# A change to a kernel

A Trainium2 kernel in Tile for eight cores. Each change is traced through the code before it is run; then its result is given, and at the end why.

## The inputs

From the reference program:

~~~python
kernel_name = 'mk_audio_tower_d1_tok_audfeat768_r4_da238d'
~~~

The reference program's inputs, by name, type and shape, before any split over the cores:

~~~text
x: bfloat16 [64, 256, 192]
L0_tok_W_w: bfloat16 [192, 192]
L0_tok_W_b: bfloat16 [192]
L0_tok_b: bfloat16 [192]
L0_tok_V_w: bfloat16 [1, 192]
L0_tok_V_b: bfloat16 [1]
L0_tok_P_w: bfloat16 [192, 192]
L0_tok_P_b: bfloat16 [192]
L0_attn_basis_w: bfloat16 [64, 192]
L0_attn_core: bfloat16 [64, 64]
L0_attn_head_residual: bfloat16 [12, 64, 64]
L0_attn_value_w: bfloat16 [192, 192]
L0_attn_value_b: bfloat16 [192]
L0_ffn_gate_weight: bfloat16 [8, 192]
L0_ffn_gate_bias: bfloat16 [8]
L0_ffn_w1: bfloat16 [8, 128, 192]
L0_ffn_w2: bfloat16 [8, 192, 128]
L0_ffn_w3: bfloat16 [8, 128, 192]
L0_ffn_sw1: bfloat16 [128, 192]
L0_ffn_sw2: bfloat16 [192, 128]
L0_ffn_sw3: bfloat16 [128, 192]
~~~

## The kernel

This version passes the check below.

~~~python
import concourse.bass as bass
import concourse.tile as tile
from concourse import mybir
from concourse.libnrt import (
    PhysicalAddress,
    get_dma_mask_from_physical,
    logical_to_physical_core_id,
)
F32 = mybir.dt.float32
BF = mybir.dt.bfloat16
FH = mybir.dt.float16
AF = mybir.ActivationFunctionType
OP = mybir.AluOpType
AX = mybir.AxisListType
NB = 8
P = 127
D = 192
NH = 12
E = 9
EPS = 1e-5
def input_shard_spec():
    every = ("core_a", "core_b", "hbm")
    return {
        "x": (every, None, None),
        "L0_ffn_w1": (every, None, None),
        "L0_ffn_w3": (every, None, None),
        "L0_ffn_w2": (every, None, None),
    }
def _gather_route(arm):
    me = arm.logical % 8
    dst = logical_to_physical_core_id(arm.logical - me, arm.node_id_4, trn_type="TRN2")
    src = logical_to_physical_core_id(arm.logical, arm.node_id_4, trn_type="TRN2")
    pa = PhysicalAddress.from_phys(dst)
    return me, pa.rid, pa.pnc, get_dma_mask_from_physical(src, dst)
def kernel(tc, ins, outs):
    nc = tc.nc
    out = outs[0][:]
    ins = {k: v[:] for k, v in ins.items()}
    with (
        tc.tile_pool(name="const", bufs=1) as cp,
        tc.tile_pool(name="work", bufs=2) as wp,
        tc.tile_pool(name="small", bufs=3) as sp,
        tc.tile_pool(name="ps", bufs=1, space=bass.MemoryType.PSUM) as ps,
    ):
        _body(tc, nc, ins, out, cp, wp, sp, ps)
def _body(tc, nc, ins, out, cp, wp, sp, ps):
    V, S, G, T, SY = nc.vector, nc.scalar, nc.gpsimd, nc.tensor, nc.sync
    nbufs = {"s": 4, "c": 2, "m": 2}
    def small(tag, dtype=F32):
        return ps.tile([128, 512] if dtype == F32 else [128, 1024], dtype, name=tag, tag=tag, bufs=nbufs[tag])
    x = ins["x"]
    xt = cp.tile([128, NB, 2, D], BF, name="xt")
    xs = cp.tile([128, NB, 2, D], BF, name="xs")
    W1 = cp.tile([128, 192], BF, name="W1")
    W1x = cp.tile([128, 192], BF, name="W1x")
    W2z = cp.tile([128, 192], BF, name="W2z")
    W2y = cp.tile([128, 192], BF, name="W2y")
    BDn = cp.tile([128, 128], BF, name="BDn")
    Ww = ins["L0_tok_W_w"]
    ident = cp.tile([128, 128], BF, name="ident")
    G.memset(ident[:], 0.0)
    G.affine_select(out=ident[:], in_=ident[:], compare_op=OP.not_equal, fill=1.0, base=0,
                    pattern=[[-1, 128]], channel_multiplier=1)
    idh = cp.tile([128, 128], FH, name="idh")
    G.tensor_copy(out=idh[:], in_=ident[:])
    V.memset(W2z[64:128, :], 0.0)
    V.memset(W2y[0:64, :], 0.0)
    S.dma_start(out=W1[:], in_=Ww[0:128, :])
    S.dma_start(out=W2z[0:64, :], in_=Ww[128:192, :])
    for b0, n in ((0, 2), (2, 2), (4, 4)):
        if b0 == 4:
            SY.dma_start(out=W2y[64:128, :], in_=Ww[128:192, :])
        SY.dma_start(out=xt[:, b0:b0 + n], in_=x[b0:b0 + n].rearrange("b (j l) f -> j b l f", l=2))
    vec = cp.tile([128, 2, 3], BF, name="vec")
    srcs = (ins["L0_tok_W_b"], ins["L0_tok_b"], ins["L0_tok_V_w"][0])
    for k in range(3):
        S.dma_start(out=vec[:, 0, k:k + 1], in_=srcs[k][0:128].unsqueeze(1))
    for k in range(3):
        for l in range(2):
            G.dma_start(out=vec[64 * l:64 * l + 64, 1, k:k + 1], in_=srcs[k][128:192].unsqueeze(1))
    vb_bc = cp.tile([128, 1], BF, name="vbb")
    G.dma_start(out=vb_bc[:], in_=ins["L0_tok_V_b"].partition_broadcast(128))
    bas = cp.tile([64, D], BF, name="bas")
    SY.dma_start(out=bas[:], in_=ins["L0_attn_basis_w"][:, :])
    val = cp.tile([96, 2, D], BF, name="val")
    SY.dma_start(out=val[:], in_=ins["L0_attn_value_w"].rearrange("(c p) f -> p c f", p=96))
    Paug = cp.tile([96, 2, 193], BF, name="Paug")
    SY.dma_start(out=Paug[:, :, 0:192], in_=ins["L0_tok_P_w"].rearrange("(c p) f -> p c f", p=96))
    SY.dma_start(out=Paug[:, :, 192:193], in_=ins["L0_tok_P_b"].rearrange("(c p one) -> p c one", p=96, one=1))
    core = cp.tile([128, 64], BF, name="core")
    hr = cp.tile([128, NH, 64], BF, name="hr")
    for u in range(2):
        SY.dma_start(out=core[64 * u:64 * u + 64, :], in_=ins["L0_attn_core"][:, :])
        SY.dma_start(out=hr[64 * u:64 * u + 64], in_=ins["L0_attn_head_residual"].rearrange("h r s -> r h s"))
    for h in range(2):
        b0 = 4 * h
        SY.dma_start(out=xs[0:P, b0:b0 + 4],
                     in_=x[b0:b0 + 4, 2:256, :].rearrange("b (j l) f -> j b l f", l=2))
    vbias = cp.tile([128, D], BF, name="vbias")
    SY.dma_start(out=vbias[:], in_=ins["L0_attn_value_b"].partition_broadcast(128))
    gw = cp.tile([8, D], BF, name="gw")
    SY.dma_start(out=gw[:], in_=ins["L0_ffn_gate_weight"][:, :])
    gbias = cp.tile([128, 8], BF, name="gbias")
    SY.dma_start(out=gbias[:], in_=ins["L0_ffn_gate_bias"].partition_broadcast(128))
    w13 = cp.tile([128, 2, 2, D], BF, name="w13")
    w2n = cp.tile([96, 2, 2, 128], BF, name="w2n")
    for k, (n1, n3, n2) in enumerate((("L0_ffn_w1", "L0_ffn_w3", "L0_ffn_w2"), ("L0_ffn_sw1", "L0_ffn_sw3", "L0_ffn_sw2"))):
        a1, a3, a2 = ((ins[n][0] if k == 0 else ins[n]) for n in (n1, n3, n2))
        SY.dma_start(out=w13[:, k, 0, :], in_=a1)
        SY.dma_start(out=w13[:, k, 1, :], in_=a3)
        SY.dma_start(out=w2n[:, k], in_=a2.rearrange("(c p) i -> p c i", p=96))
    WT = cp.tile([128, 6, 128], BF, name="WT")
    WA, WB, BD = WT[:, 0:3], WT[:, 3:5], WT[:, 5]
    biasT = cp.tile([128, 2], F32, name="biasT")
    Vc = cp.tile([128, 3], BF, name="Vc")
    warm = cp.tile([128, 512], BF, name="warm")
    def fill(n, tag="m"):
        wps = small(tag)
        for _ in range(n):
            T.matmul(wps[:], lhsT=warm[:, 0:128], rhs=warm[:], start=True, stop=True, skip_group_check=True)
    def prep_tok():
        V.memset(warm[:], 0.0)
        fill(8)
        V.memset(W1x[:], 0.0)
        V.memset(BDn[:], 0.0)
        V.memset(Vc[:], 0.0)
        V.tensor_copy(out=W1x[:, 64:128], in_=W1[:, 128:192])
    def prep_w():
        pw = small("m", BF)
        V.tensor_copy(out=BDn[0:64, 0:64], in_=W2z[0:64, 128:192])
        V.tensor_copy(out=BDn[64:128, 64:128], in_=W2y[64:128, 128:192])
        fill(1)
        for k, m in enumerate((W1[:, 0:128], W2z[:, 0:128], W2y[:, 0:128], W1x[:, 64:192], W1x[:, 0:128], BDn[:])):
            T.transpose(pw[:, 128 * k:128 * k + 128], m, ident[:])
        V.tensor_copy(out=WT[:].rearrange("p a n -> p (a n)"), in_=pw[:, 0:768])
    def prep_vec():
        V.tensor_tensor(out=biasT[:], in0=vec[:, :, 0], in1=vec[:, :, 1], op=OP.add)
    def prep_vc():
        V.tensor_copy(out=Vc[:, 0:1], in_=vec[:, 0, 2:3])
        for l in range(2):
            V.tensor_copy(out=Vc[64 * l:64 * l + 64, 1 + l:2 + l], in_=vec[64 * l:64 * l + 64, 1, 2:3])
    xTa = cp.tile([128, 2, 2, 512], BF, name="xTa")
    xTb = cp.tile([128, 2, 512], BF, name="xTb")
    A1 = cp.tile([128, 2, 2, 512], BF, name="A1")
    A2 = cp.tile([128, 2, 512], BF, name="A2")
    w = cp.tile([128, NB, 4], F32, name="w")
    B = cp.tile([128, NB, 4, P], FH, name="B")
    attT = cp.tile([128, 2, NB * P], FH, name="attT")
    G.memset(attT[96:97, 1, :], 1.0)
    xc = [wp.tile([128, 4, 2, 64], BF, name="xc", tag="xc") for _ in range(2)]
    def tok_x(h):
        for q in (0, 2):
            i = V.tensor_copy(out=xc[h][:, q:q + 2], in_=xt[:, 4 * h + q:4 * h + q + 2, :, 128:192])
        return i
    def tok_a(h):
        ta, tb = small("s", BF), small("s", BF)
        for q in range(4):
            T.transpose(tb[:, q * 128:q * 128 + 128], xt[:, 4 * h + q, 1, 0:128], ident[:])
        S.copy(out=xTb[:, h, :], in_=tb[:, 0:512])
        for q in range(4):
            T.transpose(ta[:, q * 128:q * 128 + 128], xt[:, 4 * h + q, 0, 0:128], ident[:])
            T.transpose(ta[:, 512 + q * 128:640 + q * 128], xc[h][:, q].rearrange("p l f -> p (l f)"), ident[:])
        return V.tensor_copy(out=xTa[:, h].rearrange("p l n -> p (l n)"), in_=ta[:])
    def tok_b(h):
        for l in range(2):
            a = small("s")
            T.matmul(a[:], lhsT=WA[:, 0, :], rhs=(xTb[:, h, :] if l else xTa[:, h, 0, :]), start=True, stop=False)
            T.matmul(a[:], lhsT=WB[:, l, :], rhs=xTa[:, h, 1, :], start=False, stop=True)
            S.activation(out=A1[:, h, l, :], in_=a[:], func=AF.Tanh, bias=biasT[:, 0:1])
        a2 = small("s")
        T.matmul(a2[:], lhsT=WA[:, 1, :], rhs=xTa[:, h, 0, :], start=True, stop=False)
        T.matmul(a2[:], lhsT=WA[:, 2, :], rhs=xTb[:, h, :], start=False, stop=False)
        T.matmul(a2[:], lhsT=BD[:], rhs=xTa[:, h, 1, :], start=False, stop=True)
        S.activation(out=A2[:, h], in_=a2[:], func=AF.Tanh, bias=biasT[:, 1:2])
    def tok_c(h):
        sc = small("c")
        for q in range(4):
            for s in range(2):
                c0 = q * 4 + 2 * s
                n0 = q * 128 + s
                T.matmul(sc[0:P, c0:c0 + 2], lhsT=A2[:, h, n0:n0 + P], rhs=Vc[:, 1:3], start=True, stop=False, skip_group_check=True)
                for l in range(2):
                    mm = T.matmul(sc[0:P, c0 + l:c0 + l + 1], lhsT=A1[:, h, l, n0:n0 + P], rhs=Vc[:, 0:1], start=False, stop=True, skip_group_check=True)
        return mm, sc
    def tok_s(h, sc):
        s4 = sp.tile([128, 4, 4], F32, name="s4")
        V.tensor_scalar(out=s4[0:P].rearrange("p a b -> p (a b)"), in0=sc[0:P, 0:16], scalar1=vb_bc[0:P], scalar2=None, op0=OP.add)
        mx = sp.tile([128, 4], F32, name="mx4")
        V.tensor_reduce(out=mx[0:P], in_=s4[0:P], axis=AX.X, op=OP.max)
        V.tensor_tensor(out=s4[0:P], in0=s4[0:P], in1=mx[0:P].unsqueeze(2).to_broadcast([P, 4, 4]), op=OP.subtract)
        e4 = sp.tile([128, 4, 4], F32, name="e4")
        S.activation(out=e4[0:P], in_=s4[0:P], func=AF.Exp)
        z4 = sp.tile([128, 4], F32, name="z4")
        V.tensor_reduce(out=z4[0:P], in_=e4[0:P], axis=AX.X, op=OP.add)
        r4 = sp.tile([128, 4], F32, name="r4")
        V.reciprocal(out=r4[0:P], in_=z4[0:P])
        V.tensor_tensor(out=w[0:P, 4 * h:4 * h + 4, :], in0=e4[0:P], in1=r4[0:P].unsqueeze(2).to_broadcast([P, 4, 4]), op=OP.mult)
        for q in range(4):
            b = 4 * h + q
            if q >= 2 and h == 0:
                V.tensor_tensor(out=B[0:P, b], in0=idh[0:P, 0:P].unsqueeze(1).to_broadcast([P, 4, P]),
                                in1=w[0:P, b, :].unsqueeze(2).to_broadcast([P, 4, P]), op=OP.mult)
                continue
            G.affine_select(out=B[0:P, b], in_=w[0:P, b, :].unsqueeze(2).to_broadcast([P, 4, P]),
                            compare_op=OP.is_equal, fill=0.0, base=0, pattern=[[0, 4], [-1, P]], channel_multiplier=1)
    def tok_d(h):
        at = [small("s"), small("s")]
        for q in range(4):
            b = 4 * h + q
            for c in range(2):
                for k in range(4):
                    src = (xt if k < 2 else xs)[0:P, b, k % 2, 96 * c:96 * c + 96]
                    mm = T.matmul(at[c][0:96, q * P:q * P + P], lhsT=src, rhs=B[0:P, b, k, :], start=(k == 0), stop=(k == 3))
        return at
    def tok_e(h, at):
        V.tensor_copy(out=attT[0:96, 0, h * 508:h * 508 + 508], in_=at[0][0:96, 0:508])
        S.copy(out=attT[0:96, 1, h * 508:h * 508 + 508], in_=at[1][0:96, 0:508])
    R = cp.tile([96, 2, 512], FH, name="R")
    Wall = cp.tile([128, 2, 512], FH, name="Wall")
    Mh = cp.tile([128, NH, 64], BF, name="Mh")
    basc = cp.tile([64, D], FH, name="basc")
    valc = cp.tile([96, 2, D], FH, name="valc")
    G.memset(R[:, :, 0:192], 0.0)
    for c in range(2):
        G.tensor_copy(out=R[:, c, 96 * c:96 * c + 96], in_=ident[0:96, 0:96])
    def prep_proj():
        bm = sp.tile([64, 1], F32, name="bm")
        V.tensor_reduce(out=bm[:], in_=bas[:], axis=AX.X, op=OP.add)
        V.tensor_scalar(out=bm[:], in0=bm[:], scalar1=1.0 / D, scalar2=None, op0=OP.mult)
        V.tensor_scalar(out=basc[:], in0=bas[:], scalar1=bm[:], scalar2=None, op0=OP.subtract)
        vm = sp.tile([96, 2], F32, name="vm")
        V.tensor_reduce(out=vm[:], in_=val[:], axis=AX.X, op=OP.add)
        V.tensor_scalar(out=vm[:], in0=vm[:], scalar1=1.0 / D, scalar2=None, op0=OP.mult)
        for c in range(2):
            V.tensor_scalar(out=valc[:, c, :], in0=val[:, c, :], scalar1=vm[:, c:c + 1], scalar2=None, op0=OP.subtract)
    def prep_r():
        rp = small("m", FH)
        for c in range(2):
            o = c * 256
            T.transpose(rp[0:96, o:o + 64], basc[:, 96 * c:96 * c + 96], idh[0:64, 0:64])
            for c2 in range(2):
                T.transpose(rp[0:96, o + 64 + 96 * c2:o + 160 + 96 * c2], valc[:, c2, 96 * c:96 * c + 96], idh[0:96, 0:96])
        rv = rp[0:96, 0:512].rearrange("p (c n) -> p c n", c=2)
        S.copy(out=R[:, :, 192:256], in_=rv[:, :, 0:64])
        S.copy(out=R[:, :, 256:512], in_=rv[:, :, 0:256])
    def prep_wall():
        for c in range(2):
            m = 96 if c == 0 else 97
            wq = small("m")
            for k in range(2):
                T.matmul(wq[0:m, :], lhsT=Paug[:, k, 96 * c:96 * c + m], rhs=R[:, k, :], start=(k == 0), stop=(k == 1))
            S.copy(out=Wall[0:m, c, :], in_=wq[0:m, :])
    hs = cp.tile([128, 64], F32, name="hs")
    def prep_hs():
        V.tensor_reduce(out=hs[:], in_=hr[:].rearrange("p h s -> p s h"), axis=AX.X, op=OP.add)
    def prep_head():
        cm = sp.tile([128, 64], F32, name="cm")
        V.tensor_tensor(out=cm[:], in0=core[:], in1=hs[:], op=OP.subtract)
        V.tensor_scalar(out=cm[:], in0=cm[:], scalar1=1.0 / (8 * NH), scalar2=None, op0=OP.mult)
        V.scalar_tensor_tensor(out=Mh[:], in0=hr[:], scalar=0.125, in1=cm[:].unsqueeze(1).to_broadcast([128, NH, 64]),
                               op0=OP.mult, op1=OP.add)
    hl = cp.tile([128, NB, 512], F32, name="hl")
    vaug = cp.tile([128, NB, NH + 5, 17], BF, name="vaug")
    G.memset(vaug[:, :, :, 16:17], 1.0)
    G.memset(vaug[:, :, NH:, 0:16], 0.0)
    latd = cp.tile([128, NB, 128], BF, name="latd")
    latEO = cp.tile([128, 2, NB * P], BF, name="latEO")
    G.memset(latEO[:], 0.0)
    Qs = cp.tile([128, 6, NB * P], BF, name="Qs")
    mhalf = cp.tile([128, 1], F32, name="mhalf")
    G.memset(mhalf[:], -0.5)
    def rstd_of(st, n):
        mv = sp.tile([128, 2], F32, name="mv")
        V.bn_aggr(out=mv[0:P], in_=st[0:P])
        rs = sp.tile([128, 1], F32, name="rs")
        ve = sp.tile([128, 1], F32, name="ve")
        V.tensor_scalar(out=ve[0:P], in0=mv[0:P, 1:2], scalar1=EPS, scalar2=None, op0=OP.add)
        G.tensor_tensor(out=rs[0:P], in0=ve[0:P], in1=mhalf[0:P], op=OP.pow)
        return mv, rs
    def proj_mm(h, qs=range(4), tag="s", ev=None):
        for q in qs:
            b = 4 * h + q
            pj = small(tag)
            T.matmul(pj[0:P, :], lhsT=attT[0:96, 0, b * P:b * P + P], rhs=Wall[0:96, 0, :], start=True, stop=False)
            T.matmul(pj[0:P, :], lhsT=attT[0:97, 1, b * P:b * P + P], rhs=Wall[0:97, 1, :], start=False, stop=True)
            if ev == "V":
                V.tensor_copy(out=hl[0:P, b, :], in_=pj[0:P, :])
            else:
                S.copy(out=hl[0:P, b, :], in_=pj[0:P, :])
    mvp = cp.tile([128, NB, 2], F32, name="mvp")
    vep = cp.tile([128, NB], F32, name="vep")
    rsp = cp.tile([128, NB], F32, name="rsp")
    def proj_st(b):
        st = sp.tile([128, 6], F32, name="st")
        V.bn_stats(out=st[0:P], in_=hl[0:P, b, 0:192])
        V.bn_aggr(out=mvp[0:P, b, :], in_=st[0:P])
    def proj_rs(b0):
        bs = slice(b0, b0 + 2)
        V.tensor_scalar(out=vep[0:P, bs], in0=mvp[0:P, bs, 1], scalar1=EPS, scalar2=None, op0=OP.add)
        G.tensor_tensor(out=rsp[0:P, bs], in0=vep[0:P, bs], in1=mhalf[0:P].to_broadcast([P, 2]), op=OP.pow)
    def proj_ld(b, eng):
        eng.tensor_scalar(out=latd[0:P, b, :], in0=hl[0:P, b, 192:320], scalar1=rsp[0:P, b:b + 1], scalar2=None, op0=OP.mult)
    vtmp = cp.tile([128, D], F32, name="vtmp")
    def proj_v(b, eng):
        o = vaug[0:P, b, 0:NH, 0:16]
        i = hl[0:P, b, 320:512].rearrange("p (h e) -> p h e", h=NH)
        if eng is V:
            V.scalar_tensor_tensor(out=o, in0=i, scalar=rsp[0:P, b:b + 1], in1=vbias[0:P].rearrange("p (h e) -> p h e", h=NH),
                                   op0=OP.mult, op1=OP.add)
        else:
            G.tensor_scalar(out=vtmp[0:P], in0=hl[0:P, b, 320:512], scalar1=rsp[0:P, b:b + 1], scalar2=None, op0=OP.mult)
            G.tensor_tensor(out=o, in0=vtmp[0:P].rearrange("p (h e) -> p h e", h=NH),
                            in1=vbias[0:P].rearrange("p (h e) -> p h e", h=NH), op=OP.add)
    def proj_lat(h):
        lt = small("c" if h == 0 else "m", BF)
        for q in range(4):
            T.transpose(lt[:, q * 128:q * 128 + P], latd[0:P, 4 * h + q, :], ident[0:P, 0:P])
        hh = slice(h * 508, h * 508 + 508)
        lv = lt[:, 0:512].rearrange("p (q n) -> p q n", q=4)[:, :, 0:P]
        V.tensor_copy(out=latEO[0:64, 0, hh].rearrange("p (q n) -> p q n", q=4), in_=lv[0:64])
        V.tensor_copy(out=latEO[64:128, 1, hh].rearrange("p (q n) -> p q n", q=4), in_=lv[64:128])
    def proj_q(h, prs):
        hh = slice(h * 508, h * 508 + 508)
        for p0 in prs[::2]:
            qp = [small("s" if h == 0 else "m") for _ in range(2)]
            for u in range(2):
                pr, r = p0 + u, slice(64 * u, 64 * u + 64)
                T.matmul(qp[u][:, 0:508], lhsT=Mh[r, 2 * pr:2 * pr + 2, :], rhs=latEO[r, u, hh], start=True, stop=True)
            V.tensor_copy(out=Qs[:, p0, hh], in_=qp[0][:, 0:508])
            S.copy(out=Qs[:, p0 + 1, hh], in_=qp[1][:, 0:508])
    h2 = cp.tile([128, NB, D], F32, name="h2")
    xn2 = cp.tile([128, NB, D], FH, name="xn2")
    exs, cxs = {}, {}
    def score(b, g):
        bs = slice(b * P, b * P + P)
        ex = wp.tile([128, 2, 381], BF, name="ex", bufs=4)
        sT = [small("s"), small("s")]
        for par in range(2):
            r = slice(64 * par, 64 * par + 64)
            T.matmul(sT[par][0:P, 0:381], lhsT=latEO[r, par, bs], rhs=Qs[r, 3 * g:3 * g + 3, bs], start=True, stop=True)
        for par in range(2):
            S.activation(out=ex[0:P, par, :], in_=sT[par][0:P, 0:381], func=AF.Exp)
        exs[b, g] = ex
    rzs = cp.tile([128, NB, NH], F32, name="rzs")
    ones = cp.tile([128, 1], BF, name="ones")
    G.memset(ones[:], 1.0)
    flag = cp.tile([1, 1], mybir.dt.int32, name="flag")
    def guard(between):
        cl = sp.tile([128, NB * NH], F32, name="cl", bufs=1)
        rv = rzs[0:P].rearrange("p b h -> p (b h)")
        V.tensor_scalar(out=cl[0:P], in0=rv, scalar1=1e-25, scalar2=1e25, op0=OP.max, op1=OP.min)
        between()
        bad = sp.tile([128, NB * NH], BF, name="bad", bufs=1)
        V.tensor_tensor(out=bad[0:P], in0=cl[0:P], in1=rv, op=OP.not_equal)
        return bad
    def guard_m(bad):
        cnt = small("m")
        T.matmul(cnt[0:1, 0:NB * NH], lhsT=ones[0:P], rhs=bad[0:P], start=True, stop=True)
        V.tensor_reduce(out=flag[:], in_=cnt[0:1, 0:NB * NH], axis=AX.X, op=OP.max)
    def ctx(b, g):
        if g == 0:
            cxs[b] = small("c")
        cx, ex = cxs[b], exs.pop((b, g))
        for u in range(3):
            for par in range(2):
                hd = 2 * (3 * g + u) + par
                T.matmul(cx[0:P, hd * 17:hd * 17 + 102], lhsT=ex[0:P, par, u * P:u * P + P], rhs=vaug[0:P, b, hd:hd + 6, :],
                         start=True, stop=True, skip_group_check=True)
    mv2 = cp.tile([128, NB, 2], F32, name="mv2")
    ve2 = cp.tile([128, NB], F32, name="ve2")
    rs2 = cp.tile([128, NB], F32, name="rs2")
    cns, sts = {}, {}
    def rz_(b):
        cv = cxs[b][0:P, 0:204].rearrange("p (h e) -> p h e", h=NH)
        V.reciprocal(out=rzs[0:P, b, :], in_=cv[:, :, 16])
    def cn_(b):
        cv = cxs.pop(b)[0:P, 0:204].rearrange("p (h e) -> p h e", h=NH)
        cn = cns[b] = sp.tile([128, NH, 16], F32, name="cn")
        V.tensor_tensor(out=cn[0:P], in0=cv[:, :, 0:16], in1=rzs[0:P, b, :].unsqueeze(2).to_broadcast([P, NH, 16]), op=OP.mult)
    def h2_(b, eng):
        cn = cns.pop(b)
        eng.tensor_tensor(out=h2[0:P, b, :], in0=cn[0:P].rearrange("p h e -> p (h e)"), in1=hl[0:P, b, 0:192], op=OP.add)
    def st_(b):
        st = sts[b] = sp.tile([128, 6], F32, name="st")
        V.bn_stats(out=st[0:P], in_=h2[0:P, b, :])
    def ag_(b):
        V.bn_aggr(out=mv2[0:P, b, :], in_=sts.pop(b)[0:P])
    def ve_(b):
        V.tensor_scalar(out=ve2[0:P, b:b + 1], in0=mv2[0:P, b, 1:2], scalar1=EPS, scalar2=None, op0=OP.add)
        G.tensor_tensor(out=rs2[0:P, b:b + 1], in0=ve2[0:P, b:b + 1], in1=mhalf[0:P], op=OP.pow)
    def xn_(b):
        V.tensor_scalar(out=xn2[0:P, b, :], in0=h2[0:P, b, :], scalar1=mv2[0:P, b, 0:1], scalar2=rs2[0:P, b:b + 1],
                        op0=OP.subtract, op1=OP.mult)
    def fin2(b, eng=None):
        fs = [lambda: rz_(b)]
        if b % 4:
            fs.append(lambda: st_(b - 1))
        fs.append(lambda: cn_(b))
        if b % 4:
            fs.append(lambda: ag_(b - 1))
        if b % 4 > 1:
            fs.append(lambda: xn_(b - 2))
        if b % 4:
            fs.append(lambda: ve_(b - 1))
        fs.append(lambda: h2_(b, eng or G))
        return fs
    WF = 576
    wown = [cp.tile([128, WF], BF, name=f"wown{k}") for k in range(2)]
    wexp = cp.tile([128, 8, WF], BF, name="wexp")
    def w13T(e, wh, c):
        we = wexp[:, e] if e < 8 else wown[1][:]
        return we[64 - 64 * wh:128 - 64 * wh, 256:384] if c else we[:, 128 * wh:128 * wh + 128]
    def w2T(e):
        return wexp[:, e, 384:576] if e < 8 else wown[1][:, 384:576]
    gT = cp.tile([128, 2, 8], BF, name="gT")
    G.memset(gT[0:64, 1, :], 0.0)
    def prep_gw():
        pg = small("m", BF)
        T.transpose(pg[:, 0:8], gw[:, 0:128], ident[0:8, 0:8])
        T.transpose(pg[64:128, 8:16], gw[:, 128:192], ident[0:8, 0:8])
        V.tensor_copy(out=gT[:, 0, :], in_=pg[:, 0:8])
        V.tensor_copy(out=gT[64:128, 1, :], in_=pg[64:128, 8:16])
    def prep_w13(k):
        pt = small("m", BF)
        for wh in range(2):
            T.transpose(pt[:, 128 * wh:128 * wh + 128], w13[:, k, wh, 64 * wh:64 * wh + 128], ident[:])
        T.transpose(pt[64:128, 256:384], w13[:, k, 0, 128:192], ident[:])
        T.transpose(pt[0:64, 256:384], w13[:, k, 1, 0:64], ident[:])
        for c in range(2):
            T.transpose(pt[:, 384 + 96 * c:480 + 96 * c], w2n[:, k, c, :], ident[0:96, 0:96])
        return pt
    def prep_w13_ev(k, pt):
        cp_ = S.copy if k else V.tensor_copy
        cp_(out=wown[k][:], in_=pt[:, 0:576])
    selb = cp.tile([128, 8], F32, name="selb")
    tie = cp.tile([128, 8], F32, name="tie")
    def prep_gate():
        for e in range(8):
            G.memset(tie[:, e:e + 1], -2e-7 * e)
        G.tensor_tensor(out=selb[:], in0=gbias[:], in1=tie[:], op=OP.add)
    cwT_d = nc.dram_tensor("cwT_d", [2, 32, P], BF)
    pieces = ((0, 4), (4, 3), (7, 1))
    stages = [nc.dram_tensor(f"stage{k}", [8, n, P, D], BF)[:] for k, (_, n) in enumerate(pieces)]
    osb = cp.tile([128, NB, D], BF, name="osb")
    cwb = cp.tile([128, 2, 4, 8, P], BF, name="cwb")
    ths = [cp.tile([128, 32], F32, name=f"th{h}") for h in range(2)]
    cws = [cp.tile([128, 4, 8], BF, name=f"cw{h}") for h in range(2)]
    dummy = cp.tile([128, 1], F32, name="dummy")
    gss = [cp.tile([128, 4, 8], F32, name=f"gs{h}") for h in range(2)]
    for h in range(2):
        G.memset(gss[h][:, :, 4:8], -1e30)
    def norm_x(h):
        xp = small("m", FH)
        for q in range(4):
            b = 4 * h + q
            for c in range(2):
                T.transpose(xp[:, c * 512 + q * 128:c * 512 + q * 128 + P], xn2[0:P, b, 64 * c:64 * c + 128], idh[0:P, 0:P])
        V.tensor_copy(out=xnTs[h][:].rearrange("p c (q n) -> p c q n", q=4),
                      in_=xp[:].rearrange("p (c q n) -> p c q n", c=2, q=4)[:, :, :, 0:P])
    def norm_l(h):
        lg = small("m")
        for q in range(4):
            qs = slice(q * P, q * P + P)
            T.matmul(lg[0:P, 8 * q:8 * q + 8], lhsT=xnTs[h][:, 0, qs], rhs=gT[:, 0, :], start=True, stop=False)
            T.matmul(lg[0:P, 8 * q:8 * q + 8], lhsT=xnTs[h][:, 1, qs], rhs=gT[:, 1, :], start=False, stop=True)
        th = ths[h]
        S.activation(out=th[0:P], in_=lg[0:P, 0:32], func=AF.Tanh, scale=0.5)
    def gate(h):
        th, gs = ths[h], gss[h]
        sg = sp.tile([128, 4, 8], F32, name="sg")
        V.tensor_scalar(out=sg[0:P].rearrange("p a b -> p (a b)"), in0=th[0:P], scalar1=0.5, scalar2=0.5, op0=OP.mult, op1=OP.add)
        yield
        sv = sp.tile([128, 4, 8], F32, name="sv")
        V.tensor_tensor(out=sv[0:P], in0=sg[0:P], in1=selb[0:P].unsqueeze(1).to_broadcast([P, 4, 8]), op=OP.add)
        yield
        svp = sv[0:P].rearrange("p a (g k) -> p a g k", k=2)
        V.tensor_tensor(out=gs[0:P, :, 0:4], in0=svp[:, :, :, 0], in1=svp[:, :, :, 1], op=OP.add)
        yield
        m8 = sp.tile([128, 4, 8], F32, name="m8")
        for q in range(4):
            V.max(out=m8[0:P, q, :], in_=gs[0:P, q, :])
        yield
        gm = sp.tile([128, 4, 4], F32, name="gm")
        V.tensor_tensor(out=gm[0:P], in0=gs[0:P, :, 0:4], in1=m8[0:P, :, 1:2].to_broadcast([P, 4, 4]), op=OP.is_lt)
        yield
        ms = sp.tile([128, 4, 8], F32, name="ms")
        V.scalar_tensor_tensor(out=ms[0:P].rearrange("p a (g k) -> p (a g) k", k=2),
                               in0=gm[0:P].rearrange("p a g -> p (a g)").unsqueeze(2).to_broadcast([P, 16, 2]),
                               scalar=-1e30, in1=sv[0:P].rearrange("p a (g k) -> p (a g) k", k=2), op0=OP.mult, op1=OP.add)
        yield
        m9 = sp.tile([128, 4, 8], F32, name="m9")
        for q in range(4):
            V.max(out=m9[0:P, q, :], in_=ms[0:P, q, :])
        yield
        sel = sp.tile([128, 4, 8], F32, name="sel")
        V.tensor_tensor(out=sel[0:P], in0=ms[0:P], in1=m9[0:P, :, 1:2].to_broadcast([P, 4, 8]), op=OP.is_ge)
        yield
        V.tensor_tensor(out=sel[0:P], in0=sel[0:P], in1=sg[0:P], op=OP.mult)
        yield
        sm = sp.tile([128, 4], F32, name="sm")
        V.tensor_reduce(out=sm[0:P], in_=sel[0:P], axis=AX.X, op=OP.add)
        yield
        V.tensor_scalar(out=sm[0:P], in0=sm[0:P], scalar1=1e-6, scalar2=None, op0=OP.add)
        yield
        rc = sp.tile([128, 4], F32, name="rc")
        V.reciprocal(out=rc[0:P], in_=sm[0:P])
        yield
        cw = cws[h]
        V.tensor_tensor(out=cw[0:P], in0=sel[0:P], in1=rc[0:P].unsqueeze(2).to_broadcast([P, 4, 8]), op=OP.mult)
    def gate_c(h):
        ct = small("m", BF)
        T.transpose(ct[0:32, 0:P], cws[h][0:P].rearrange("p a b -> p (a b)"), ident[0:P, 0:P])
        cs = sp.tile([32, P], BF, name="cs")
        V.tensor_copy(out=cs[:], in_=ct[0:32, 0:P])
        SY.dma_start(out=cwT_d[h], in_=cs[:])
        for e in (0, 4):
            SY.dma_start(out=cwb[:, h, :, e:e + 4, :].rearrange("p a e n -> p a (e n)"),
                         in_=cwT_d[h].rearrange("(a e) n -> a (e n)", a=4)[:, e * P:(e + 4) * P].partition_broadcast(128))
    def mix(gen, fns):
        for f in fns:
            f()
            if gen is not None:
                next(gen, None)
    xnTs = [cp.tile([128, 2, 508], FH, name=f"xnT{h}") for h in range(2)]
    ggs = [cp.tile([128, E, 508], BF, name=f"gg{h}") for h in range(2)]
    pre_up = {8: [cp.tile([128, 508], BF, name=n) for n in ("psl", "ph3")]}
    turn = [0]
    parts = ((0, 0, 4), (1, 0, 3), (1, 3, 1))
    def cols(pt):
        h, q0, nq = parts[pt]
        return h, slice(q0 * P, (q0 + nq) * P), nq * P
    def ffn_up_a(pt, e, sl, h3, tag="s"):
        h, cs, n = cols(pt)
        xnT = xnTs[h]
        hp = [small(tag), small(tag)]
        turn[0] ^= 1
        for k in range(2):
            for wh in range(2):
                if (k == 0) == (turn[0] == 1):
                    lh, rh = w13T(e, wh, 0), xnT[:, wh, cs]
                else:
                    lh, rh = w13T(e, wh, 1), xnT[64 - 64 * wh:128 - 64 * wh, 1 - wh, cs]
                T.matmul(hp[wh][:, 0:n], lhsT=lh, rhs=rh, start=(k == 0), stop=(k == 1))
        S.activation(out=sl[:, 0:n], in_=hp[0][:, 0:n], func=AF.Silu)
        S.copy(out=h3[:, 0:n], in_=hp[1][:, 0:n])
    def ffn_gg(pt, e, sl, h3):
        h, cs, n = cols(pt)
        V.tensor_tensor(out=ggs[h][:, e, cs], in0=h3[:, 0:n], in1=sl[:, 0:n], op=OP.mult)
    def ffn_up(pt, e):
        sl = wp.tile([128, 508], BF, name="sl", bufs=6)
        h3 = wp.tile([128, 508], BF, name="h3", bufs=6)
        ffn_up_a(pt, e, sl, h3)
        return lambda: ffn_gg(pt, e, sl, h3)
    def ffn_cw(pt, e, eng=None):
        h, q0, nq = parts[pt]
        g4 = ggs[h][:, e, q0 * P:(q0 + nq) * P].rearrange("p (a n) -> p a n", a=nq)
        (eng or V).tensor_tensor(out=g4, in0=g4, in1=cwb[:, h, q0:q0 + nq, e, :], op=OP.mult)
    ys = {}
    def ffn_down(pt, es, first=False, last=False):
        h, q0, nq = parts[pt]
        if first:
            ys[pt] = [small("cmc"[pt]) for _ in range((nq + 1) // 2)]
        for i, e in enumerate(es):
            for q in range(nq):
                c0 = (q0 + q) * P
                T.matmul(ys[pt][q // 2][0:P, (q % 2) * D:(q % 2) * D + D], lhsT=ggs[h][:, e, c0:c0 + P], rhs=w2T(e),
                         start=(first and i == 0 and q % 2 == 0), stop=(last and i == len(es) - 1), skip_group_check=True)
        if last:
            for u in range((nq + 1) // 2):
                b0, n = 4 * h + q0 + 2 * u, min(2, nq - 2 * u)
                V.tensor_tensor(out=osb[0:P, b0:b0 + n].rearrange("p a d -> p (a d)"), in0=ys[pt][u][0:P, 0:n * D],
                                in1=h2[0:P, b0:b0 + n].rearrange("p a d -> p (a d)"), op=OP.add)
    ov = out.rearrange("(r b) p d -> r p b d", b=NB)
    def send(cc, k):
        b0, n_b = pieces[k]
        stage = stages[k]
        hb = slice(b0, b0 + n_b)
        for arm in tc.SwitchCoreId([mybir.EngineType.Pool, mybir.EngineType.SP], n=256):
            me, rid, pnc, mask = _gather_route(arm)
            if me == 0:
                n = 0
                for r in range(1, 8):
                    src = logical_to_physical_core_id(arm.logical + r, arm.node_id_4, trn_type="TRN2")
                    n += bin(get_dma_mask_from_physical(src, int(arm) % 128)).count("1")
                SY.dma_start(out=ov[0, :, hb], in_=osb[0:P, hb])
                cc.wait_entry_barrier(synchronizes=[stage])
                cc.wait_inc(cc.sems[k], n, acquire=[stage])
                of = out.rearrange("(r b) p d -> r b (p d)", b=NB)
                sf = stage.rearrange("r b p d -> r b (p d)")
                SY.dma_start(out=of[1:8, hb].rearrange("r b n -> r (b n)").rearrange("r (u n) -> r u n", u=16),
                            in_=sf[1:8].rearrange("r b n -> r (b n)").rearrange("r (u n) -> r u n", u=16))
            else:
                cc.remote_dma(stage[me].rearrange("b p d -> p b d"), osb[0:P, hb, :], remote_sem=cc.sems[k],
                              pid=pnc, routing_id=rid, dma_engine_mask=mask)
    def redo_batch(b):
        bs = bass.ds(b * P, P)
        b1 = bass.ds(b, 1)
        cx = small("c")
        for pr in range(6):
            sc = small("m")
            for par in range(2):
                T.matmul(sc[0:P, par * P:par * P + P], lhsT=Qs[:, pr, bs], rhs=latEO[:, par, bs], start=True, stop=True,
                         skip_group_check=True)
            sv = sc[0:P, 0:254].rearrange("p (u m) -> p u m", u=2)
            mx = sp.tile([128, 2], F32, name="gmx", bufs=1)
            V.tensor_reduce(out=mx[0:P], in_=sv, axis=AX.X, op=OP.max)
            df = sp.tile([128, 2, P], F32, name="gdf", bufs=1)
            V.tensor_tensor(out=df[0:P], in0=sv, in1=mx[0:P].unsqueeze(2).to_broadcast([P, 2, P]), op=OP.subtract)
            pe = sp.tile([128, 2, P], BF, name="gpe", bufs=1)
            S.activation(out=pe[0:P], in_=df[0:P], func=AF.Exp)
            pt = small("m", BF)
            for par in range(2):
                T.transpose(pt[0:P, par * 128:par * 128 + P], pe[0:P, par, :], ident[0:P, 0:P])
            ex = sp.tile([128, 2, 128], BF, name="gex", bufs=1)
            V.tensor_copy(out=ex[0:P, :, 0:P], in_=pt[0:P, 0:256].rearrange("p (u n) -> p u n", u=2)[:, :, 0:P])
            for par in range(2):
                hd = 2 * pr + par
                T.matmul(cx[0:P, hd * 17:hd * 17 + 17], lhsT=ex[0:P, par, 0:P], rhs=vaug[0:P, b1, hd, :].rearrange("p o e -> p (o e)"),
                         start=True, stop=True, skip_group_check=True)
        cv = cx[0:P, 0:204].rearrange("p (h e) -> p h e", h=NH)
        rz = sp.tile([128, NH], F32, name="grz", bufs=1)
        V.reciprocal(out=rz[0:P], in_=cv[:, :, 16])
        cn = sp.tile([128, NH, 16], F32, name="gcn", bufs=1)
        V.tensor_tensor(out=cn[0:P], in0=cv[:, :, 0:16], in1=rz[0:P].unsqueeze(2).to_broadcast([P, NH, 16]), op=OP.mult)
        hb = h2[0:P, b1, :].rearrange("p o d -> p (o d)")
        V.tensor_tensor(out=hb, in0=cn[0:P].rearrange("p h e -> p (h e)"), in1=hl[0:P, b1, 0:192].rearrange("p o d -> p (o d)"), op=OP.add)
        st = sp.tile([128, 6], F32, name="gst", bufs=1)
        V.bn_stats(out=st[0:P], in_=hb)
        mv = sp.tile([128, 2], F32, name="gmv", bufs=1)
        V.bn_aggr(out=mv[0:P], in_=st[0:P])
        ve = sp.tile([128, 1], F32, name="gve", bufs=1)
        V.tensor_scalar(out=ve[0:P], in0=mv[0:P, 1:2], scalar1=EPS, scalar2=None, op0=OP.add)
        rs = sp.tile([128, 1], F32, name="grs", bufs=1)
        G.tensor_tensor(out=rs[0:P], in0=ve[0:P], in1=mhalf[0:P], op=OP.pow)
        V.tensor_scalar(out=xn2[0:P, b1, :].rearrange("p o d -> p (o d)"), in0=hb, scalar1=mv[0:P, 0:1], scalar2=rs[0:P],
                        op0=OP.subtract, op1=OP.mult)
    def redo(es):
        with tc.For_i(0, NB) as b:
            redo_batch(b)
        norm_x(0)
        norm_l(0)
        for e in es:
            ffn_up_a(0, e, *pre_up[e], tag="c")
    EO = (8, 0, 1, 2, 3, 4, 5, 6, 7)
    four = {mybir.EngineType.PE, mybir.EngineType.DVE, mybir.EngineType.Activation, mybir.EngineType.Pool}
    with tc.manual_schedule(engines=four):
        prep_tok()
        tok_x(0)
        prep_w()
        tok_a(0)
        prep_vec()
        fill(2)
        tok_x(1)
        prep_vc()
        tok_b(0)
        prep_proj()
        tok_a(1)
        prep_r()
        mm, sc_0 = tok_c(0)
        tok_s(0, sc_0)
        tok_b(1)
        prep_hs()
        prep_head()
        prep_wall()
        mm, sc_1 = tok_c(1)
        at_0 = tok_d(0)
        tok_s(1, sc_1)
        tok_e(0, at_0)
        pt0 = prep_w13(0)
        pt1 = prep_w13(1)
        prep_w13_ev(0, pt0)
        prep_w13_ev(1, pt1)
        proj_mm(0)
        for b in range(4):
            proj_st(b)
            if b % 2:
                proj_rs(b - 1)
        at_1 = tok_d(1)
        proj_ld(0, V)
        proj_ld(1, V)
        tok_e(1, at_1)
        proj_ld(2, V)
        proj_ld(3, V)
        proj_v(2, G)
        proj_v(3, G)
        proj_lat(0)
        proj_mm(1, [0], "m")
        proj_mm(1, [1], "m")
        proj_q(0, range(4))
        proj_st(4)
        proj_st(5)
        proj_q(0, range(4, 6))
        prep_gw()
        proj_rs(4)
        proj_v(0, V)
    prep_gate()
    with tc.collective(replica_groups=[list(range(8))], shared_outs=[wexp[:], *stages], sems=4) as cc:
        cc.remote_dma_broadcast_einops(wexp[:], wown[0][:], remote_sem=cc.sems[3], repeat="R p f -> S p R f")
        with tc.manual_schedule(engines=four):
            items = [(b, g) for b in range(NB) for g in range(2)]
            proj_mm(1, [2], "m", "V")
            score(*items[0])
            proj_mm(1, [3], "m", "V")
            score(*items[1])
            proj_st(6)
            proj_st(7)
            proj_rs(6)
            proj_v(1, V)
            proj_ld(4, V)
            proj_ld(5, V)
            pre = {2: lambda: proj_lat(1), 3: lambda: proj_q(1, [0, 1]),
                   4: lambda: proj_q(1, [2, 3]), 5: lambda: proj_q(1, [4, 5]),
                   14: lambda: fill(2, "s"), 15: lambda: fill(1, "s")}
            post = {0: lambda: (proj_ld(6, V), proj_ld(7, V)),
                    1: lambda: (proj_v(4, G), proj_v(5, G)),
                    2: lambda: mix(None, fin2(0)),
                    4: lambda: mix(None, fin2(1)),
                    5: lambda: proj_v(6, V),
                    6: lambda: mix(None, fin2(2)),
                    7: lambda: proj_v(7, V),
                    8: lambda: mix(None, fin2(3, V)),
                    9: lambda: (st_(3), xn_(2), ag_(3), ve_(3)),
                    10: lambda: (mix(None, fin2(4)), xn_(3)),
                    12: lambda: mix(None, fin2(5)),
                    13: lambda: (norm_x(0), cc.wait_inc(cc.sems[3], 16, acquire=[wexp[:]])),
                    14: lambda: mix(None, fin2(6))}
            for i, (b, g) in enumerate(items):
                if i in pre:
                    pre[i]()
                if i + 2 < 16:
                    score(*items[i + 2])
                ctx(b, g)
                if i in post:
                    post[i]()
            S.activation(out=dummy[:], in_=mhalf[:], func=AF.Silu)
            no = [lambda: None]
            rz_(7)
            gd = guard(lambda: None)
            cn_(7)
            norm_l(0)
            guard_m(gd)
            ffn_up_a(0, 8, *pre_up[8])
            h2_(7, V)
            xn_(5)
            bad = nc.values_load(flag[0:1, 0:1], min_val=0, max_val=128)
            with tc.If(bad > 0):
                redo((8,))
            st_(6)
            st_(7)
            ag_(6)
            ag_(7)
            ve_(6)
            ve_(7)
            g0 = gate(0)
            u0 = ffn_up(0, 0)
            mix(g0, [lambda: ffn_gg(0, 8, *pre_up[8])] + 2 * no)
            u1 = ffn_up(0, 1)
            mix(g0, [lambda: xn_(6), lambda: xn_(7)] + no)
            u2 = ffn_up(0, 2)
            mix(g0, [u0] + 2 * no + [u1] + 6 * no)
            norm_x(1)
            u3 = ffn_up(0, 3)
            gate_c(0)
            norm_l(1)
            u2()
            g1 = gate(1)
            u4 = ffn_up(0, 4)
            mix(g1, 2 * no + [u3] + 2 * no)
            u5 = ffn_up(0, 5)
            mix(g1, 2 * no + [u4] + 2 * no)
            u6 = ffn_up(0, 6)
            mix(g1, 2 * no + [u5] + 2 * no)
            u7 = ffn_up(0, 7)
            gate_c(1)
            u6()
            u7()
            for e in (6, 7):
                ffn_cw(0, e, G)
            ffn_cw(0, 0)
            ffn_cw(0, 1)
            v = ffn_up(1, 0)
            ffn_down(0, [8], first=True)
            v()
            ffn_cw(0, 2)
            ffn_cw(0, 3)
            v = ffn_up(1, 1)
            ffn_down(0, [0, 1])
            v()
            ffn_cw(0, 4)
            ffn_cw(0, 5)
            v = ffn_up(1, 2)
            ffn_down(0, [2, 3])
            v()
            ffn_cw(1, 0)
            v = ffn_up(1, 3)
            ffn_down(0, [4, 5])
            v()
            ffn_cw(1, 1)
            v = ffn_up(1, 4)
            ffn_down(0, [6, 7], last=True)
            send(cc, 0)
            v()
            ffn_cw(1, 2)
            for e in range(5, 8):
                v = ffn_up(1, e)
                ffn_cw(1, e - 2)
                v()
            v = ffn_up(1, 8)
            ffn_down(1, [0, 1], first=True)
            ffn_cw(1, 6)
            v()
            ffn_cw(1, 7)
            v = ffn_up(2, 0)
            ffn_down(1, [2, 3, 4])
            v()
            ffn_cw(2, 0)
            v = ffn_up(2, 1)
            ffn_down(1, [5, 6])
            v()
            ffn_cw(2, 1)
            v = ffn_up(2, 2)
            ffn_down(1, [7, 8], last=True)
            send(cc, 1)
            v()
            ffn_cw(2, 2)
            for e in range(3, 8):
                v = ffn_up(2, e)
                v()
                ffn_cw(2, e)
            v = ffn_up(2, 8)
            v()
            ffn_down(2, EO[1:] + (8,), first=True, last=True)
        for k in range(2, 3):
            send(cc, k)
~~~

## The check

Each version is built for the chip and then run in the instruction-level simulator with its race detector on. The run must end, and the outputs must be finite and agree with the reference within bounds. A version can fail by a data race, a semaphore race, a deadlock, NaN or inf, wrong values, a read of memory that it has not written, or a refusal by the build. The simulator fills memory that was never written with NaN and refuses most reads of bytes that still belong to an earlier tile. Tile gives a tile its slot at its first write; tiles of one tag take their slots in the order in which the code first writes them, while other ready work may be reordered; a deadlock over slots is found when the kernel is built. The race detector takes semaphore waits and drains, with what follows from them, as order. Queue order serves between TensorE's matmuls and transposes, except in the row-tile case below; on another engine it does not order a compute instruction's write after an earlier compute instruction's read, whatever the distance. It also counts as data races, when nothing orders them, two engines on one PSUM bank and 32-partition quadrant, reads included; two matmuls from different row tiles of one tiling mode into one bank and quadrant; and two Pool instructions in which different Q7 cores both read or both write the same 16 partitions, the cores being counted from each operand's start partition. A wait on an engine's compute instruction covers its earlier compute instructions. Most reads of SBUF or PSUM bytes last written under another tensor's name are refused, padding included.

## Change 1, to the kernel above

~~~diff
--- before.py
+++ after.py
@@ -407,9 +407,9 @@
     WF = 576
     wown = [cp.tile([128, WF], BF, name=f"wown{k}") for k in range(2)]
     wexp = cp.tile([128, 8, WF], BF, name="wexp")
-    def w13T(e, wh, c):
+    def w13T(e, k, half):
         we = wexp[:, e] if e < 8 else wown[1][:]
-        return we[64 - 64 * wh:128 - 64 * wh, 256:384] if c else we[:, 128 * wh:128 * wh + 128]
+        return we[64 * half:64 * half + 64, 128 * k:128 * k + 128]
     def w2T(e):
         return wexp[:, e, 384:576] if e < 8 else wown[1][:, 384:576]
     gT = cp.tile([128, 2, 8], BF, name="gT")
@@ -422,10 +422,11 @@
         V.tensor_copy(out=gT[64:128, 1, :], in_=pg[64:128, 8:16])
     def prep_w13(k):
         pt = small("m", BF)
-        for wh in range(2):
-            T.transpose(pt[:, 128 * wh:128 * wh + 128], w13[:, k, wh, 64 * wh:64 * wh + 128], ident[:])
-        T.transpose(pt[64:128, 256:384], w13[:, k, 0, 128:192], ident[:])
-        T.transpose(pt[0:64, 256:384], w13[:, k, 1, 0:64], ident[:])
+        for j in range(3):
+            for half in range(2):
+                wh = half ^ (j == 2)
+                c0 = 64 * ((0, 1), (1, 2), (0, 2))[j][half]
+                T.transpose(pt[64 * half:64 * half + 64, 128 * j:128 * j + 128], w13[:, k, wh, c0:c0 + 64], ident[:])
         for c in range(2):
             T.transpose(pt[:, 384 + 96 * c:480 + 96 * c], w2n[:, k, c, :], ident[0:96, 0:96])
         return pt
@@ -524,7 +525,6 @@
     xnTs = [cp.tile([128, 2, 508], FH, name=f"xnT{h}") for h in range(2)]
     ggs = [cp.tile([128, E, 508], BF, name=f"gg{h}") for h in range(2)]
     pre_up = {8: [cp.tile([128, 508], BF, name=n) for n in ("psl", "ph3")]}
-    turn = [0]
     parts = ((0, 0, 4), (1, 0, 3), (1, 3, 1))
     def cols(pt):
         h, q0, nq = parts[pt]
@@ -533,14 +533,11 @@
         h, cs, n = cols(pt)
         xnT = xnTs[h]
         hp = [small(tag), small(tag)]
-        turn[0] ^= 1
-        for k in range(2):
-            for wh in range(2):
-                if (k == 0) == (turn[0] == 1):
-                    lh, rh = w13T(e, wh, 0), xnT[:, wh, cs]
-                else:
-                    lh, rh = w13T(e, wh, 1), xnT[64 - 64 * wh:128 - 64 * wh, 1 - wh, cs]
-                T.matmul(hp[wh][:, 0:n], lhsT=lh, rhs=rh, start=(k == 0), stop=(k == 1))
+        for j in range(3):
+            for half in range(2):
+                wh = half ^ (j == 2)
+                blk = half if j == 2 else j
+                T.matmul(hp[wh][:, 0:n], lhsT=w13T(e, j, half), rhs=xnT[64 * half:64 * half + 64, blk, cs], start=(j == 0), stop=(j == 2))
         S.activation(out=sl[:, 0:n], in_=hp[0][:, 0:n], func=AF.Silu)
         S.copy(out=h3[:, 0:n], in_=hp[1][:, 0:n])
     def ffn_gg(pt, e, sl, h3):
@@ -758,13 +755,13 @@
             mix(g0, [lambda: xn_(6), lambda: xn_(7)] + no)
             u2 = ffn_up(0, 2)
             mix(g0, [u0] + 2 * no + [u1] + 6 * no)
-            norm_x(1)
             u3 = ffn_up(0, 3)
             gate_c(0)
+            norm_x(1)
+            u4 = ffn_up(0, 4)
             norm_l(1)
             u2()
             g1 = gate(1)
-            u4 = ffn_up(0, 4)
             mix(g1, 2 * no + [u3] + 2 * no)
             u5 = ffn_up(0, 5)
             mix(g1, 2 * no + [u4] + 2 * no)
@@ -782,23 +779,22 @@
             ffn_down(0, [8], first=True)
             v()
             ffn_cw(0, 2)
+            v = ffn_up(1, 1)
             ffn_cw(0, 3)
-            v = ffn_up(1, 1)
             ffn_down(0, [0, 1])
-            v()
             ffn_cw(0, 4)
+            v()
             ffn_cw(0, 5)
             v = ffn_up(1, 2)
-            ffn_down(0, [2, 3])
+            ffn_down(0, [2, 3, 4])
+            v()
+            v = ffn_up(1, 3)
+            ffn_down(0, [5, 6, 7], last=True)
+            send(cc, 0)
             v()
             ffn_cw(1, 0)
-            v = ffn_up(1, 3)
-            ffn_down(0, [4, 5])
-            v()
             ffn_cw(1, 1)
             v = ffn_up(1, 4)
-            ffn_down(0, [6, 7], last=True)
-            send(cc, 0)
             v()
             ffn_cw(1, 2)
             for e in range(5, 8):
~~~

### Trace

1. Hunks, in order.
   - `w13T(e, k, half)`: returns a 64-row by 128-column block of `wexp`/`wown`, one of three column blocks, lower or upper half.
   - `prep_w13`: six transposes of [128, 64] into `pt` (tag "m", BF) replace four. Columns 0:384 still carry w1/w3 and 384:576 carry w2.
   - `turn` is removed.
   - `ffn_up_a`: six matmuls with 64 contraction rows replace four (two K=128, two K=64). They write `hp[0]`, `hp[1]` (tag "s", or "c" in `redo`).
   - `norm_x(1)` moves behind `gate_c(0)`, and `ffn_up(0, 4)` moves ahead of `norm_l(1)`.
   - The `ffn_cw`/`ffn_up(1, ·)`/`ffn_down(0, ·)` sequence is regrouped, and `send(cc, 0)` comes earlier.

2. Weight layout: does each block hold the right chunk? Number the 64-wide feature chunks 0, 1, 2.
   - j=0: half 0 has wh=0, c0=0; half 1 has wh=1, c0=64.
   - j=1: half 0 has wh=0, c0=64; half 1 has wh=1, c0=128.
   - j=2: half 0 has wh=1, c0=0; half 1 has wh=0, c0=128.

   So w1 has chunks 0, 1, 2 and w3 has chunks 1, 2, 0. Each transpose takes `w13[:, k, wh, c0:c0 + 64]`, [128, 64], and gives [64, 128] at partitions `64 * half`. The output shape fits, and `ident` is 128 square for K=128.

3. Is every byte of `pt[:, 0:576]` written before `cp_(out=wown[k][:], in_=pt[:, 0:576])`? Columns 0:384 are filled by three blocks on both partition halves, and 384:576 by the two w2n transposes on all 128 partitions. Fully covered. The two halves are different column tiles on disjoint quadrants of one bank, which the Trainium skill's PSUM page allows at one time. All contract from row 0, so these writes do not split into different 64-row tiles. Each transpose has an even, unit-step run of 128 BF elements, so the word-pair rule is met.

4. Does the rhs match? `norm_x` puts features `64 * c : 64 * c + 128` in `xnT[:, c]`: block 0 holds chunks 0, 1 and block 1 holds chunks 1, 2.
   - j=0, blk 0: half 0 is chunk 0, half 1 is chunk 1; these match w1 chunk 0 and w3 chunk 1.
   - j=1, blk 1: half 0 is chunk 1, half 1 is chunk 2; these match w1 chunk 1 and w3 chunk 2.
   - j=2, blk=half: half 0 is block 0 rows 0:64, chunk 0, for w3; half 1 is block 1 rows 64:128, chunk 2, for w1.

   Both sums are complete, so the arithmetic is right. lhsT and rhs start at the same partition, 0 or 64, in every trip.

5. Accumulation flags: `start=(j == 0), stop=(j == 2)`. `hp[0]` is started by j=0/half 0 and `hp[1]` by j=0/half 1; each is its own bank of 512 fp32 with one group open. No group clears another's bits.

6. Which row tile writes which bank? With 64 rows the row tile is set by the SBUF start partition. The six matmuls of a call are:
   - rows 0-63 into `hp[0]` (j=0)
   - rows 64-127 into `hp[1]` (j=0)
   - rows 0-63 into `hp[0]` (j=1)
   - rows 64-127 into `hp[1]` (j=1)
   - rows 0-63 into `hp[1]` (j=2, wh=1)
   - rows 64-127 into `hp[0]` (j=2, wh=0)

   So `hp[0]` is written by row tile 0 twice and then by row tile 64. `hp[1]` gets row tile 64 twice and then row tile 0. All have M=128 and K=64, one tiling mode, and outputs on all 128 partitions, so all four quadrants are shared.

7. Does anything order the j=1 write of `hp[0]` before the j=2 write? Both are TensorE instructions. Queue order is stated to serve except across row tiles, and this pair is across row tiles. Tile gives two TensorE instructions queue order only.

   A semaphore wait on the later matmul would help if it led back to the earlier one. Its inputs are `wexp`/`wown[1]` and `xnT`, both already awaited by the j=0 matmuls. The slots of `hp[0]` and `hp[1]` are awaited at their first writes in j=0. No instruction of another engine reads `hp` until `S.activation(out=sl[:, 0:n], in_=hp[0][:, 0:n], func=AF.Silu)`, after all six. Nothing stands between. The Trainium skill's PSUM page says different row tiles must not reach one bank at once, that software must synchronise them, and that two such writes raise the collision error or, for narrow outputs, give wrong sums.

8. Could the earlier form have had the same pair? There, K=64 matmuls for wh=0 used rows 64-127 into `hp[0]` only and for wh=1 rows 0-63 into `hp[1]` only. The other writer of each bank was a K=128 matmul, another tiling mode. The new pairing is therefore a new kind of conflict. It occurs in every call, first in `ffn_up_a(0, 8, *pre_up[8])`, n=508, on tag "s", before the branch on `bad`.

9. Remaining moves: is there a slot cycle or lost input?
   - `norm_x(1)` needs `xn_(6)`, `xn_(7)`, issued two mixes earlier. Tag "m" is then `ct`, `xp`, `lg`, each freed by a copy or activation issued right behind it.
   - `g1` starts after `norm_l(1)`; its three mixes still give 15 steps, more than the 13 segments of `gate`.
   - `u4` is called in the second mix, as before.

10. Regrouped downs: `ffn_down(0, [2, 3, 4])` follows `ffn_cw(0, 2)`, `(0, 3)`, `(0, 4)`. `ffn_down(0, [5, 6, 7], last=True)` follows `ffn_cw(0, 5)` and the Pool calls for 6, 7. `ffn_cw(1, 0)` and `ffn_cw(1, 1)` come after their `v()` and before `ffn_down(1, [0, 1], first=True)`. `send(cc, 0)` follows the write of `osb`. Tag "sl" has at most three pending, under 6. These moves close.

11. Weighing: layout, values, slots and regrouped order hold. The one fault is the unordered pair of row tiles in one bank, certain on every schedule because no semaphore can lie between the two matmuls. No operand seen is illegal to the builder, so the build should succeed and the race detector should object at the first `ffn_up_a`. The forecast is a data race in PSUM.

Verdict before the run: it fails with a data race (chance of passing: 4 in 100).

### Result

The version failed with a data race.

~~~text
concourse.bass_interp.WorkerRaceCondition: Worker process crashed during simulation: 1 (exit code 1), 2 (exit code 1), 3 (exit code 1), 4 (exit code 1), 5 (exit code 1), 6 (exit code 1), 7 (exit code 1), 8 (exit code 1)
Worker 1 raised bass_rust.PsumBankConflict: PSUM bank conflict (core 0): PE WRITE(s_1013) and the earlier PE WRITE(s_1013) both use PSUM bank 2, partitions 0-31, and nothing orders them: the earlier instruction is PE instruction #766 and engine PE is only synchronized with PE instructions through #740. PSUM collision: two Tensor Engine matmuls from different row tiles (stationary operands at SBUF partitions 64 and 0, tiling mode 64x128) write the same PSUM bank quadrant (partitions 0-127 and 0-127) without ordering. The PE array runs different row tiles of one tiling mode concurrently; on trn2 [cut]
Prior Instruction I-1017 :  PE Matmult out=[dt.float32@s_1013_set:[[512, 128], [1, 508]]] in=[dt.float16@xnT0_233_set+65532:[[1016, 64], [1, 508]], dt.bfloat16@wown1_216_set+36992:[[576, 64], [1, 128]]] start_tensor_calc=False stop_tensor_calc=False tile_size=(64, 128) tile_position=(64, 0) ldweights=False  layer=timed_kernel
Current Instruction I-1018 :  PE Matmult out=[dt.float32@s_1013_set:[[512, 128], [1, 508]]] in=[dt.float16@xnT0_233_set:[[1016, 64], [1, 508]], dt.bfloat16@wown1_216_set+256:[[576, 64], [1, 128]]] start_tensor_calc=False stop_tensor_calc=True tile_size=(64, 128) tile_position=(0, 0) ldweights=False  layer=timed_kernel
Prior Instruction Traceback:
File "kernel.py", line 45, in kernel
_body(tc, nc, ins, out, cp, wp, sp, ps)
File "kernel.py", line 739, in _body
ffn_up_a(0, 8, *pre_up[8])
File "kernel.py", line 540, in ffn_up_a
T.matmul(hp[wh][:, 0:n], lhsT=w13T(e, j, half), rhs=xnT[64 * half:64 * half + 64, blk, cs], start=(j == 0), stop=(j == 
~~~

## Trying a fix

Steps 6 and 7 found it: s_1013 is `hp[1]`, bank 2; I-1017 is j=1 from partition 64, I-1018 is j=2 from partition 0. `hp[0]` has the mirrored pair. Each bank needs a single row tile, hence every chunk of `xnT` on both halves.

~~~diff
--- before.py
+++ after.py
@@ -425,7 +425,6 @@
         for j in range(3):
             for half in range(2):
-                wh = half ^ (j == 2)
-                c0 = 64 * ((0, 1), (1, 2), (0, 2))[j][half]
-                T.transpose(pt[64 * half:64 * half + 64, 128 * j:128 * j + 128], w13[:, k, wh, c0:c0 + 64], ident[:])
+                c0 = 64 * ((0, 1), (1, 2), (2, 0))[j][half]
+                T.transpose(pt[64 * half:64 * half + 64, 128 * j:128 * j + 128], w13[:, k, half, c0:c0 + 64], ident[:])
         for c in range(2):
             T.transpose(pt[:, 384 + 96 * c:480 + 96 * c], w2n[:, k, c, :], ident[0:96, 0:96])
@@ -452,11 +451,16 @@
         G.memset(gss[h][:, :, 4:8], -1e30)
     def norm_x(h):
-        xp = small("m", FH)
+        xp, xq = small("m", FH), small("m", FH)
         for q in range(4):
             b = 4 * h + q
             for c in range(2):
                 T.transpose(xp[:, c * 512 + q * 128:c * 512 + q * 128 + P], xn2[0:P, b, 64 * c:64 * c + 128], idh[0:P, 0:P])
-        V.tensor_copy(out=xnTs[h][:].rearrange("p c (q n) -> p c q n", q=4),
+            for half in range(2):
+                c0 = 128 - 128 * half
+                T.transpose(xq[64 * half:64 * half + 64, q * 128:q * 128 + P], xn2[0:P, b, c0:c0 + 64], idh[0:P, 0:P])
+        V.tensor_copy(out=xnTs[h][:, 0:2].rearrange("p c (q n) -> p c q n", q=4),
                       in_=xp[:].rearrange("p (c q n) -> p c q n", c=2, q=4)[:, :, :, 0:P])
+        V.tensor_copy(out=xnTs[h][:, 2].rearrange("p (q n) -> p q n", q=4),
+                      in_=xq[:, 0:512].rearrange("p (q n) -> p q n", q=4)[:, :, 0:P])
     def norm_l(h):
         lg = small("m")
@@ -523,5 +527,5 @@
             if gen is not None:
                 next(gen, None)
-    xnTs = [cp.tile([128, 2, 508], FH, name=f"xnT{h}") for h in range(2)]
+    xnTs = [cp.tile([128, 3, 508], FH, name=f"xnT{h}") for h in range(2)]
     ggs = [cp.tile([128, E, 508], BF, name=f"gg{h}") for h in range(2)]
     pre_up = {8: [cp.tile([128, 508], BF, name=n) for n in ("psl", "ph3")]}
@@ -536,7 +540,5 @@
         for j in range(3):
             for half in range(2):
-                wh = half ^ (j == 2)
-                blk = half if j == 2 else j
-                T.matmul(hp[wh][:, 0:n], lhsT=w13T(e, j, half), rhs=xnT[64 * half:64 * half + 64, blk, cs], start=(j == 0), stop=(j == 2))
+                T.matmul(hp[half][:, 0:n], lhsT=w13T(e, j, half), rhs=xnT[64 * half:64 * half + 64, j, cs], start=(j == 0), stop=(j == 2))
         S.activation(out=sl[:, 0:n], in_=hp[0][:, 0:n], func=AF.Silu)
         S.copy(out=h3[:, 0:n], in_=hp[1][:, 0:n])
~~~

Rows 0-63 now write only `hp[0]` with w1 chunks 0, 1, 2, and rows 64-127 only `hp[1]` with w3 chunks 1, 2, 0, so no bank sees two row tiles. The third block costs 2032 bytes per partition, likely available. `norm_x` holds both "m" slots, whose earlier readers are already issued. The remaining risk is a fault in the regrouped tail, which the run never reached. Chance of passing: 86 in 100.

The patched version passed the check.

The run confirms that six matmuls with 64 contraction rows per call pass once each bank keeps one row tile; the patched version was not run on a chip. The patch cures the fault and keeps the change. It gives up a second "m" slot, eight more transposes and one more copy per `norm_x`. "Each bank needs a single row tile" is too strong: a semaphore wait between the pair would also order it. No run tested the regrouped tail alone.

## Why change 1 failed

The rule that decides the case comes from the Trainium skill's PSUM page and the race check: writes from different row tiles of one tiling mode to one bank and quadrant must be ordered, and queue order does not do it. Before the change, each bank's two matmuls had 128 and 64 contraction rows, two tiling modes. A chip would meet the fault too: the PSUM page reports error 1004 measured for such writes at four or more fp32 columns.

The trace in hindsight. The forecast before the first run was right. Step 7 decided it, on the row-tile list of step 6. It reasons on `hp[0]`, while the detector stopped first at the like pair in `hp[1]`, which step 6 also lists. Step 3's run of 128 elements holds for the six `w13` transposes only: the two `w2n` transposes write runs of 96, which is also even, so its conclusion stands. The failing run confirms the place, `ffn_up_a(0, 8, *pre_up[8])`, and that the build succeeds. It stopped there, so, apart from the slots, which the build had checked, it does not test the later moves of steps 9 and 10. The patched version keeps those moves and passes, which agrees with both steps; its `norm_x` takes two "m" tiles where step 9 counts one.

To carry over. When a matmul is split into 64-row pieces, list for each PSUM bank the SBUF start partition of every matmul that writes it. An accumulation group whose pieces are in one tiling mode and start at both 0 and 64 needs a wait or an explicit drain between them, since TensorE queue order does not cover row tiles of one mode; a data layout in which all the pieces that write one bank and quadrant keep one start partition removes the need.
